# Last batch's epilogue: late feed-forward matmuls regrouped, bank of the late gates moved, vector order changed, more TensorE warm-up matmuls

A Trainium2 kernel in raw Bass, reviewed for correctness before it was run.

## The reference

~~~python
import numpy as np
import jax
import jax.numpy as jnp
def _softmax(x, axis=-1):
    return jax.nn.softmax(x, axis=axis)
def _gelu(x):
    return jax.nn.gelu(x, approximate=True)
def _silu(x):
    return jax.nn.silu(x)
def _sigmoid(x):
    return jax.nn.sigmoid(x)
def _layernorm(x, axis=-1, eps=1e-05):
    m = jnp.mean(x, axis=axis, keepdims=True)
    v = jnp.var(x, axis=axis, keepdims=True)
    return (x - m) / jnp.sqrt(v + eps)
def _scatter_add(tgt, idx, src, axis=0):
    return tgt.at[idx].add(src)
def _segment_sum(src, seg, n):
    return jax.ops.segment_sum(src, seg, n)
kernel_name = 'mk_perceiver_d1_seqx_r4_095fae'
def setup_inputs(seed: int=0):
    np.random.seed(seed)
    _w = jnp.asarray
    def _rec_inputs():
        import jax
        import jax.numpy as jnp
        _rk = jax.random.key(seed)
        x = -0.0002928 + 1 * jax.random.normal(jax.random.fold_in(_rk, 1), (4, 256, 256), jnp.float32)
        _lenS = 256 - jax.random.randint(jax.random.fold_in(_rk, 7), (4,), 0, max(1, 256 // 4) + 1, jnp.int32)
        _lenS2 = 4096 - jax.random.randint(jax.random.fold_in(_rk, 8), (4,), 0, max(1, 4096 // 4) + 1, jnp.int32)
        _ctx_1024P = jax.random.normal(jax.random.fold_in(_rk, 11), (4, 16, 256), jnp.float32)
        _ctx_1024c = jax.random.dirichlet(jax.random.fold_in(_rk, 511), 0.3 * jnp.ones((16,), jnp.float32), (4, 4096))
        _ctx_1024t = jnp.einsum('bsk,bkd->bsd', _ctx_1024c, _ctx_1024P)
        _ctx_1024t = _ctx_1024t * jax.lax.rsqrt(jnp.mean(jnp.square(_ctx_1024t)) + 1e-12) * 0.953939
        ctx_1024 = -1.39393e-06 + 0.999914 * (_ctx_1024t + 0.3 * jax.random.normal(jax.random.fold_in(_rk, 611), (4, 4096, 256), jnp.float32))
        return (x, ctx_1024)
    x, ctx_1024 = _rec_inputs()
    def _L0_xattn_setup():
        import jax, jax.numpy as jnp
        import numpy as np
        D_MODEL = 256
        N_HEADS = 16
        D_HEAD = D_MODEL // N_HEADS
        key = jax.random.key(seed)
        ks = jax.random.split(key, 11)
        B, T = (2, 512)
        s = 1.0 / np.sqrt(D_MODEL)
        return {'query': jax.random.normal(ks[0], (B, T, D_MODEL), dtype=jnp.float32), 'key': jax.random.normal(ks[1], (B, T, D_MODEL), dtype=jnp.float32), 'value': jax.random.normal(ks[2], (B, T, D_MODEL), dtype=jnp.float32), 'Wq': jax.random.normal(ks[3], (D_MODEL, D_MODEL), dtype=jnp.float32) * s, 'bq': jnp.zeros((D_MODEL,), dtype=jnp.float32), 'Wk': jax.random.normal(ks[4], (D_MODEL, D_MODEL), dtype=jnp.float32) * s, 'bk': jnp.zeros((D_MODEL,), dtype=jnp.float32), 'Wv': jax.random.normal(ks[5], (D_MODEL, D_MODEL), dtype=jnp.float32) * s, 'bv': jnp.zeros((D_MODEL,), dtype=jnp.float32), 'Wh': jax.random.normal(ks[6], (D_MODEL, D_MODEL), dtype=jnp.float32) * s, 'bh': jnp.zeros((D_MODEL,), dtype=jnp.float32)}
    _L0_xattn_all = _L0_xattn_setup()
    _L0_xattn_in = {k: v for k, v in _L0_xattn_all.items() if k in ('Wq', 'bq', 'Wk', 'bk', 'Wv', 'bv', 'Wh', 'bh')}
    del _L0_xattn_all
    def _L0_attn_setup():
        import jax, jax.numpy as jnp
        import numpy as np
        EMBED = 256
        HEADS = 16
        HD = EMBED // HEADS
        M = 32
        R = 2
        EPS = 1e-06
        C_CONST = 2.0 + EPS
        CHUNK = 128
        def _features(x, omega, quad_nodes, quad_weights):
            B, H, T, D = x.shape
            xn = x / jnp.maximum(jnp.linalg.norm(x, axis=-1, keepdims=True), 1e-12)
            proj = jnp.einsum('bhtd,rhdm->rbhtm', xn, omega)
            s = quad_nodes[:, None, None, None, None]
            sqrt_2s = jnp.sqrt(2.0 * jnp.maximum(s, 0.0))
            arg = jnp.clip(proj * sqrt_2s - s, -20.0, 20.0)
            feat = jnp.exp(arg) / np.sqrt(M).astype(np.float32)
            feat = feat * jnp.sqrt(jnp.maximum(quad_weights, 0.0))[:, None, None, None, None]
            return jnp.transpose(feat, (1, 2, 3, 0, 4)).reshape(B, H, T, R * M)
        key = jax.random.key(seed)
        ks = jax.random.split(key, 4)
        B, T = (2, 512)
        x = jax.random.normal(ks[0], (B, T, EMBED), jnp.float32)
        Wqkv = jax.random.normal(ks[1], (EMBED, 3 * EMBED), jnp.float32) * 0.02
        bqkv = jnp.zeros((3 * EMBED,), jnp.float32)
        Wout = jax.random.normal(ks[2], (EMBED, EMBED), jnp.float32) * 0.02
        bout = jnp.zeros((EMBED,), jnp.float32)
        omega = jax.random.normal(ks[3], (R, HEADS, HD, M), jnp.float32)
        nodes, weights = np.polynomial.laguerre.laggauss(R)
        quad_nodes = jnp.asarray(nodes / C_CONST, jnp.float32)
        quad_weights = jnp.asarray(weights * (C_CONST / 4.0), jnp.float32)
        return {'x': x, 'Wqkv': Wqkv, 'bqkv': bqkv, 'Wout': Wout, 'bout': bout, 'omega': omega, 'quad_nodes': quad_nodes, 'quad_weights': quad_weights}
    _L0_attn_all = _L0_attn_setup()
    _L0_attn_in = {k: v for k, v in _L0_attn_all.items() if k in ('Wqkv', 'bqkv', 'Wout', 'bout', 'omega', 'quad_nodes', 'quad_weights')}
    del _L0_attn_all
    def _L0_ffn_setup():
        import jax, jax.numpy as jnp
        import numpy as np
        DIM = 256
        HIDDEN = 768
        SCALE = 1.0 / 127.0
        def _dequant(w_int, dtype):
            return w_int.astype(dtype) * jnp.asarray(SCALE, dtype)
        key = jax.random.key(seed)
        k_x, k_g, k_u, k_d = jax.random.split(key, 4)
        x = jax.random.normal(k_x, (4, 512, DIM), dtype=jnp.float32)
        w_gate = jax.random.randint(k_g, (HIDDEN, DIM), -127, 128, dtype=jnp.int32)
        w_up = jax.random.randint(k_u, (HIDDEN, DIM), -127, 128, dtype=jnp.int32)
        w_down = jax.random.randint(k_d, (DIM, HIDDEN), -127, 128, dtype=jnp.int32)
        return {'x': x, 'w_gate': w_gate, 'w_up': w_up, 'w_down': w_down}
    _L0_ffn_all = _L0_ffn_setup()
    _L0_ffn_in = {k: v for k, v in _L0_ffn_all.items() if k in ('w_gate', 'w_up', 'w_down')}
    del _L0_ffn_all
    return {'x': x, 'ctx_1024': ctx_1024, 'L0_xattn_Wq': _L0_xattn_in['Wq'], 'L0_xattn_bq': _L0_xattn_in['bq'], 'L0_xattn_Wk': _L0_xattn_in['Wk'], 'L0_xattn_bk': _L0_xattn_in['bk'], 'L0_xattn_Wv': _L0_xattn_in['Wv'], 'L0_xattn_bv': _L0_xattn_in['bv'], 'L0_xattn_Wh': _L0_xattn_in['Wh'], 'L0_xattn_bh': _L0_xattn_in['bh'], 'L0_attn_Wqkv': _L0_attn_in['Wqkv'], 'L0_attn_bqkv': _L0_attn_in['bqkv'], 'L0_attn_Wout': _L0_attn_in['Wout'], 'L0_attn_bout': _L0_attn_in['bout'], 'L0_attn_omega': _L0_attn_in['omega'], 'L0_attn_quad_nodes': _L0_attn_in['quad_nodes'], 'L0_attn_quad_weights': _L0_attn_in['quad_weights'], 'L0_ffn_w_gate': _L0_ffn_in['w_gate'], 'L0_ffn_w_up': _L0_ffn_in['w_up'], 'L0_ffn_w_down': _L0_ffn_in['w_down']}
def reference(x, ctx_1024, L0_xattn_Wq, L0_xattn_bq, L0_xattn_Wk, L0_xattn_bk, L0_xattn_Wv, L0_xattn_bv, L0_xattn_Wh, L0_xattn_bh, L0_attn_Wqkv, L0_attn_bqkv, L0_attn_Wout, L0_attn_bout, L0_attn_omega, L0_attn_quad_nodes, L0_attn_quad_weights, L0_ffn_w_gate, L0_ffn_w_up, L0_ffn_w_down):
    import jax
    import jax.numpy as jnp
    def _L0_xattn_ref(query, key, value, Wq, bq, Wk, bk, Wv, bv, Wh, bh):
        import jax, jax.numpy as jnp
        import numpy as np
        D_MODEL = 256
        N_HEADS = 16
        D_HEAD = D_MODEL // N_HEADS
        B, T_src, _ = query.shape
        T_dst = key.shape[1]
        Q = query @ Wq.T + bq
        K = key @ Wk.T + bk
        V = value @ Wv.T + bv
        Q = Q.reshape(B, T_src, N_HEADS, D_HEAD).transpose(0, 2, 1, 3)
        K = K.reshape(B, T_dst, N_HEADS, D_HEAD).transpose(0, 2, 1, 3)
        V = V.reshape(B, T_dst, N_HEADS, D_HEAD).transpose(0, 2, 1, 3)
        dot = jnp.einsum('bhsd,bhtd->bhst', Q, K) / np.sqrt(D_HEAD)
        scores = jax.nn.softmax(dot, axis=-1)
        out = jnp.einsum('bhst,bhtd->bhsd', scores, V)
        out = out.reshape(B, T_src, D_MODEL)
        return out @ Wh.T + bh
    def _L0_attn_ref(x, Wqkv, bqkv, Wout, bout, omega, quad_nodes, quad_weights):
        import jax, jax.numpy as jnp
        import numpy as np
        EMBED = 256
        HEADS = 16
        HD = EMBED // HEADS
        M = 32
        R = 2
        EPS = 1e-06
        C_CONST = 2.0 + EPS
        CHUNK = 128
        def _features(x, omega, quad_nodes, quad_weights):
            B, H, T, D = x.shape
            xn = x / jnp.maximum(jnp.linalg.norm(x, axis=-1, keepdims=True), 1e-12)
            proj = jnp.einsum('bhtd,rhdm->rbhtm', xn, omega)
            s = quad_nodes[:, None, None, None, None]
            sqrt_2s = jnp.sqrt(2.0 * jnp.maximum(s, 0.0))
            arg = jnp.clip(proj * sqrt_2s - s, -20.0, 20.0)
            feat = jnp.exp(arg) / np.sqrt(M).astype(np.float32)
            feat = feat * jnp.sqrt(jnp.maximum(quad_weights, 0.0))[:, None, None, None, None]
            return jnp.transpose(feat, (1, 2, 3, 0, 4)).reshape(B, H, T, R * M)
        B, T, C = x.shape
        qkv = x @ Wqkv + bqkv
        q, k, v = jnp.split(qkv, 3, axis=-1)
        resh = lambda t: t.reshape(B, T, HEADS, HD).transpose(0, 2, 1, 3)
        q, k, v = (resh(q), resh(k), resh(v))
        qf = _features(q, omega, quad_nodes, quad_weights)
        kf = _features(k, omega, quad_nodes, quad_weights)
        Fd = R * M
        nc = T // CHUNK
        to_chunks = lambda t, last: t.reshape(B, HEADS, nc, CHUNK, last).transpose(2, 0, 1, 3, 4)
        qc = to_chunks(qf, Fd)
        kc = to_chunks(kf, Fd)
        vc = to_chunks(v, HD)
        def step(carry, inp):
            kv_state, k_state = carry
            q_ch, k_ch, v_ch = inp
            kv_prod = jnp.einsum('bhtf,bhtd->bhtfd', k_ch, v_ch)
            kv_cur = jnp.cumsum(kv_prod, axis=2) + kv_state[:, :, None]
            k_cur = jnp.cumsum(k_ch, axis=2) + k_state[:, :, None]
            ctx = jnp.einsum('bhtf,bhtfd->bhtd', q_ch, kv_cur)
            den = jnp.maximum(jnp.einsum('bhtf,bhtf->bht', q_ch, k_cur), 1e-06)
            out_ch = ctx / den[..., None]
            return ((kv_cur[:, :, -1], k_cur[:, :, -1]), out_ch)
        init = (jnp.zeros((B, HEADS, Fd, HD), jnp.float32), jnp.zeros((B, HEADS, Fd), jnp.float32))
        _, outs = jax.lax.scan(step, init, (qc, kc, vc))
        out = outs.transpose(1, 2, 0, 3, 4).reshape(B, HEADS, T, HD)
        out = out.transpose(0, 2, 1, 3).reshape(B, T, C)
        return out @ Wout + bout
    def _L0_ffn_ref(x, w_gate, w_up, w_down):
        import jax, jax.numpy as jnp
        import numpy as np
        DIM = 256
        HIDDEN = 768
        SCALE = 1.0 / 127.0
        def _dequant(w_int, dtype):
            return w_int.astype(dtype) * jnp.asarray(SCALE, dtype)
        wg = _dequant(w_gate, x.dtype)
        wu = _dequant(w_up, x.dtype)
        wd = _dequant(w_down, x.dtype)
        gate = jnp.einsum('bsd,hd->bsh', x, wg)
        up = jnp.einsum('bsd,hd->bsh', x, wu)
        h = jax.nn.silu(gate) * up
        return jnp.einsum('bsh,dh->bsd', h, wd)
    x = x + _L0_xattn_ref(_layernorm(x, axis=-1), ctx_1024, ctx_1024, L0_xattn_Wq, L0_xattn_bq, L0_xattn_Wk, L0_xattn_bk, L0_xattn_Wv, L0_xattn_bv, L0_xattn_Wh, L0_xattn_bh)
    x = x + _L0_attn_ref(_layernorm(x, axis=-1), L0_attn_Wqkv, L0_attn_bqkv, L0_attn_Wout, L0_attn_bout, L0_attn_omega, L0_attn_quad_nodes, L0_attn_quad_weights)
    x = x + _L0_ffn_ref(_layernorm(x, axis=-1), L0_ffn_w_gate, L0_ffn_w_up, L0_ffn_w_down)
    return x
_drawn_inputs = setup_inputs
def setup_inputs(seed=0):
    import zlib
    import numpy as np
    out = dict(_drawn_inputs(seed))
    spreads = {'L0_xattn_bq': (0.0, 0.284),
     'L0_xattn_bk': (0.0, 0.8),
     'L0_xattn_bv': (0.0, 0.1),
     'L0_xattn_bh': (0.0, 0.1),
     'L0_attn_bqkv': (0.0, 0.1),
     'L0_attn_bout': (0.0, 0.1)}
    factors = {'L0_attn_omega': 8.0, 'L0_attn_quad_nodes': 4.231, 'L0_attn_quad_weights': 5.546}
    for name, (base, spread) in spreads.items():
        noise = np.random.default_rng([zlib.crc32(name.encode()), seed]).standard_normal(out[name].shape)
        drawn = base * np.exp(spread * noise) if base else spread * noise
        out[name] = jnp.asarray(drawn.astype(out[name].dtype))
    for name, factor in factors.items():
        out[name] = (out[name] * factor).astype(out[name].dtype)
    return out
~~~

## The kernel before

This version passed the check below.

Parts that the change does not touch are left out, as marked.

~~~python
import concourse.bass as bass
from concourse import mybir
from contextlib import ExitStack
FP32 = mybir.dt.float32
FP32R = mybir.dt.float32r
BF16 = mybir.dt.bfloat16
INT32 = mybir.dt.int32
ALU = mybir.AluOpType
ACT = mybir.ActivationFunctionType
AX = mybir.AxisListType
B, S, D = 4, 256, 256
T = 4096
H = 16
DH = D // H
P = 128
CI = D // P
ST = S // P
CH = 512
NCH = T // CH
TT = CH // P
GH = 4
G = H // GH
STEPS = TT * G
PAIRS = TT // 2
QUAD = 2 * 2
M, R = 32, 2
F = R * M
HID = 768
HB = HID // P
EPS = 1e-5
ROOT_SEED, ROOT_STEPS = float(0x5F3759DF), 3
QUANT = 1.0 / 127.0
KEY_PART = (0, 0, 1)
QUERY_PART = (0, 1, 0)
SLOTS = len(KEY_PART)
HALF = H // CI
ROWS = P // 2
SHIFT = 2 * HALF
APART = SLOTS + 1
LAG = 2
NPROB = 4
AHEAD = 5
BANKS_ALONE = 3
BANKS_HEAD = 4
SAMPLE = 64
DEN_LEAST, DEN_MOST = 2.0 ** -40, 2.0 ** 40
VALUE_SLOTS = {3: 0, 5: 1}
KEY_SLOTS = {9: 0, 13: 1}
FIRST_KEYS = {1: 0, 4: 1}
FIRST_VALUES = {5: 0, 8: 1}
SPLIT_SLOT = 15
SETUP_STEP = 5 * STEPS
UNITS = {0: ("k", 0, 0), 1: ("k", 0, 1), 4: ("k", 1, 0), 5: ("k", 1, 1),
         8: ("v", 0, 0), 10: ("v", 1, 0), 12: ("v", 2, 0), 13: ("v", 3, 0)}
VECTOR_ONLY = ("ln0", "ln1", "ln2", "kbd0", "kbd1", "qcopy", "qcopy0", "fullmax", "o", "on", "o2n", "ss0", "ss1", "norm0", "norm1",
               *(f"gate{k}" for k in range(HB)))
HEAD = ["ln0", "ln0T", "q", "kbd0", "max0", "max1", "kbd1", "max2", "max3", "maxT"]
HEAD_FIRST = ["ln0", "ln0T", "q", "kbd0", "kbd1", "max0", "max1", "max2", "max3", "maxT"]
HEAD_GENERAL = ["ln0", "ln0T", "q", "qcopy0", "fullmax", "maxT", "qcopy"]
AT = {"o": 1, "on": 8, "yT": 12, "wh": 13, "ln1": 13, "ln1T": 19, "qk0": 20, "ss0": 20, "qk1": 22, "ss1": 22, "v": 24,
      "norm0": 26, "norm1": 27, "qkT0": 28, "qkT1": 30,
      "feat0": 38, "feat1": 42, "A0": 46, "A1": 48, "pv0": 52, "feat2": 54, "A2": 58, "A3": 62, "feat3": 64, "pv1": 66,
      "A4": 70, "A5": 74, "pv2": 76, "A6": 78, "A7": 80, "pv3": 84, "o2n": 92, "wout": 94, "ln2": 94,
      "ln2T": 99, "gu0": 100, "gate0": 101, "gu1": 102, "gate1": 103, "gu2": 104, "gate2": 105, "gu3": 106, "gate3": 107,
      "gu4": 110, "gate4": 111, "gu5": 120, "gate5": 121, "down": 124}
TAIL = list(AT)
HEAD_AT = {"ln0": 86, "ln0T": 92, "q": 98, "kbd0": 106, "max0": 108, "kbd1": 110, "max1": 112, "max2": 115,
           "max3": 116, "maxT": 118}
LATE = [f"{n}{k}" for k in range(HB) for n in ("gu", "gate")] + ["down"]
LAST_PRODUCTS = [*(f"late{k}" for k in range(HB)), "yT0", "yT1", "wh0", "wh1", "ln1T0", "ln1T1", "qk0", "qk1", "v", "late_down", "qkT0", "qkT1",
                 "feat0", "feat1", "A0", "A1", "feat2", "pv0", "A2", "A3", "feat3", "pv1", "A4", "A5", "pv2", "A6", "A7", "pv3",
                 "o2T0", "o2T1", "y2T0", "y2T1", "wout0", "wout1", "ln2T", "gu0", "gu1", "gu2", "gu3", "gu4", "gu5",
                 "down0", "down1"]
LAST_VECTOR = ["o0", *(f"{n}{k}" for k in range(4) for n in ("late", "late_gate")), "y0", "late4", "late_gate4", "y1",
               "late5", "late_gate5", "yT0", "var1", "xn1_0", "xn1_1", "ln1T0", "qk0", "qk1", "norm0", "norm1", "qkT0",
               "feat0", "feat1", "v", "A0", "A1", "feat2", "A2", "A3", "feat3", "A4", "A5", "A6", "A7", "o2T0", "o2T1", "y2T0",
               "var2", "xn2_0", "xn2_1", "ln2T", *(f"{n}{k}" for k in range(HB) for n in ("gu", "gate")), "out0", "out1"]
LAST_SCALAR = ["o1", *(f"late{k}" for k in range(HB)), "yT1", "ln1T1", "square0", "square1", "late_down", "qkT1", "feat0", "feat1", "A0", "A1", "pv0", "feat2", "A2", "A3",
               "pv1", "feat3", "A4", "A5", "pv2", "A6", "A7", "pv3", "y2T1", *(f"gu{k}" for k in range(HB))]
LAST_POOL = ["var1", "late_out", "feat0", "feat1", "feat2", "feat3", "var2"]
LAST_BANKS = [n for g in range(G) for n in (f"A{2 * g}", f"A{2 * g + 1}", f"pv{g}")]
FEATS = [f"feat{f}" for f in range(G)]
WIDE = FEATS + [f"A{p}" for p in range(H // 2)]
GATES = [f"gu{k}" for k in range(HB)]
WIDE_QUADS = {AT[n] // QUAD for n in WIDE}
ACT_BEHIND = {n: 1 - AT[n] % 2 if AT[n] // QUAD in WIDE_QUADS else QUAD - 1 - AT[n] % QUAD for n in FEATS}
ACT_BEHIND.update({n: (QUAD - 2 if AT[n] % QUAD < 2 else QUAD - 1) - AT[n] % QUAD for n in GATES})
NEEDS = {"maxT": "max3", "qk1": "ln1T", "v": "ln1T", "qkT0": "norm0", "qkT1": "norm1",
         **{n: "qkT1" for n in FEATS}, **{f"A{p}": "qkT1" for p in range(H // 2)},
         **{f"pv{g}": f"A{2 * g + 1}" for g in range(G)},
         **{f"gu{k}": f"gate{k - 2}" if k >= 2 else "ln2T" for k in range(HB)},
         **{f"max{n}": f"kbd{n // 2}" for n in range(4)}}
class Signals(dict):
    NAMES = ("ctx_in", "ctx_split",
             "k_proj", "v_proj",
             "k_out", "v_ready",
             "k_written",
             "scores", "exp_done", "pv_done",
             "mscores", "mreduced",
# ... lines 100 to 133 left out
class Interleaved(Signals):
    def __init__(self, sem, prefix):
        super().__init__(sem, prefix, HEAD)
        self.order = [(0, n) for n in HEAD_FIRST]
        for b in range(B):
            self.order += [(tail, n) for step in range(BS) for tail, n in stages_of(b, step)]
        self.rank = {}
        for kind, (per_head, per_tail) in self.stages.items():
# ... lines 142 to 157 left out
BS = NCH * STEPS
STACKED = 16 * SLOTS
Q_STACKED = 16 * SLOTS
# ... lines 161 to 164 left out
def perceiver(nc, x, ctxT, wqT, bq, wkT, bk, wvT, bv, whT, bh, wqkv, bqkv, wout, bout,
              omega, nodes, weights, wgT, wuT, wdT, out):
    ctx = ExitStack()
    with ctx:
        def sb(name, shape, dt=FP32):
            return ctx.enter_context(nc.sbuf_tensor(name, shape, dt))
        def sem(name):
            return ctx.enter_context(nc.semaphore(name))
        def scratch(name, shape, dt):
            return nc.dram_tensor(name, shape, dt, kind="Internal").ap()
# ... lines 175 to 250 left out
        ps_s = [ctx.enter_context(nc.psum_tensor(f"ps_s{i}", [P, 1024], FP32)) for i in range(2)]
        ps_o = ctx.enter_context(nc.psum_tensor("ps_o", [P, 1024], FP32))
        ps_pa = ctx.enter_context(nc.psum_tensor("ps_pa", [P, 1024], FP32))
        ps_p, ps_a = ps_pa[:, 0:512], ps_pa[:, 512:1024]
        wk_in, wq_in, wv_in, b_in, late_in, om_in, i_in, w_ready = (
            sem(n) for n in ("wk_in", "wq_in", "wv_in", "b_in", "late_in", "om_in", "i_in", "w_ready"))
        b_turned, bv_in, wq_turned = sem("b_turned"), sem("bv_in"), sem("wq_turned")
        setup_dve, setup_pool, setup_pow = sem("setup_dve"), sem("setup_pool"), sem("setup_pow")
        hot_made, hot_rows, hot_in = sem("hot_made"), sem("hot_rows"), sem("hot_in")
        judged = sem("judged")
        fast = Interleaved(sem, "f_")
        general = Signals(sem, "g_", HEAD_GENERAL)
        last_product, last_vector, last_scalar, last_pool, o_in_last, x_last = (
            sem(n) for n in ("l_product", "l_vector", "l_scalar", "l_pool", "o_in_last", "x_last"))
        def product_of(name):
            return last_product, LAST_PRODUCTS.index(name) + 1
        def vector_of(name):
            return last_vector, LAST_VECTOR.index(name) + 1
        def scalar_of(name):
            return last_scalar, LAST_SCALAR.index(name) + 1
        def pool_of(name):
            return last_pool, LAST_POOL.index(name) + 1
        halves = [ps[:, k * 512:(k + 1) * 512] for ps in (ps_s[0], ps_s[1], ps_o) for k in range(2)]
        def last_wide(name):
            if name in FEATS:
                return ps_s[FEATS.index(name) % 2]
            return (ps_o, ps_pa)[LAST_BANKS.index(name) % 2]
        def late_bank(k):
            return (halves[0], halves[1], ps_p)[k % 3]
        def last_gate_bank(k):
            return halves[(0, 1, 4, 5)[k % 4]]
        block = ctx.enter_context(nc.Block())
        def looped_passes(eng, body, p0=0):
            body(p0, 0, p0 // 2, True, False)
            with eng.Fori(0, NCH // 2 - 1) as c:
                body(c * 2 + (p0 + 1), 1, c + p0 // 2, False, False)
                body(c * 2 + (p0 + 2), 0, c + (p0 // 2 + 1), False, False)
            body(p0 + NCH - 1, 1, p0 // 2 + NCH // 2 - 1, False, True)
        def bank_of(c, name, clock, alone):
            if not alone or name == "down":
                return ps_pa[:, :] if name in WIDE else ps_a
            if alone == "head":
                k = c.bank(clock, name) % BANKS_HEAD
                return ps_s[k // 2][:, k % 2 * 512:(k % 2 + 1) * 512]
            bank = (ps_s[0], ps_s[1], ps_o)[c.bank(clock, name) % BANKS_ALONE]
            return bank[:, :] if name in WIDE else bank[:, 0:512]
        def by_dims(rows):
            return rows.rearrange("p (a h d) -> p a d h", h=HALF, d=DH)
        def by_heads(w):
            return w[:, :, :].rearrange("p i (j d h) -> p (i j) d h", j=CI, d=DH)
        def keys_bank(q, j):
            return ps_a if (q, j) in ((0, 1), (1, 0), (1, 1), (2, 0)) else ps_p
        def head_of(b):
            return (b, b - 1, False)
# ... lines 305 to 321 left out
        def _(sp):
# ... lines 323 to 424 left out
            for b in range(B):
                for p in range(NCH):
# ... lines 427 to 453 left out
                    if b and b < B - 1 and p == AT["down"] // STEPS:
                        store(fast, tail_of(b - 1), b - 1)
            sp.wait_ge(*vector_of("o0"))
            sp.wait_ge(*scalar_of("o1"))
            for j in range(CI):
# ... lines 459 to 465 left out
            for t in range(ST):
                sp.wait_ge(*vector_of(f"out{t}"))
                sp.dma_start(out[B - 1, t * P:(t + 1) * P, :], y[:, t, :]).then_inc(fast["stored"], 16)
            sp.wait_ge(fast["stored"], (B + 1) * 16)
# ... lines 470 to 511 left out
        def _(pe):
            mm = nc.tensor.matmul
            unit_out, wide_out = [None], [0]
            def project(c, unit, q, par, bank=ps_p):
                kind, j, part = unit
                hi, lo = ctx_hi[par], ctx_lo[par]
# ... lines 518 to 659 left out
            def down_part(c, k, bank, clock=None):
# ... lines 661 to 665 left out
                return last
            def warm(bank, count):
                for _ in range(count):
                    mm(bank[:, 0:P], ident[:, :], ident[:, :], start=True, stop=True)
# ... lines 670 to 719 left out
            def fast_values(n):
                b, q, s = n // BS, n // STEPS, n % STEPS
                if b and n % BS == 0:
                    pe.wait_ge(fast["operand"], fast.at("operand", tail_of(b - 1), "o"))
                value_product(fast, n, s, q % 2, q % NCH == 0, q % NCH == NCH - 1, q * TT + s // G)
# ... lines 725 to 742 left out
            pe.wait_ge(setup_pool, 4)
            warm(ps_s[1], 10)
            pe.wait_ge(b_in, 32)
            pe.wait_ge(setup_dve, 2)
            mm(ps_s[1][:, 512:512 + 2 * CI], ident_heads, b_rows[:, :], start=True, stop=True).then_inc(b_turned, 1)
            warm(ps_s[1], 5)
            for j in range(CI):
                project_keys(0, j)
            products(fast, ["ln0T"], head_of(0), "head")
            pe.wait_ge(wq_turned, 1)
            products(fast, ["q"], head_of(0), "head")
            warm(ps_p, 10)
            products(fast, ["max0", "max1", "max2", "max3", "maxT"], head_of(0), "head")
            pe.wait_ge(setup_dve, 3)
            project_values(0, 0)
            warm(ps_a, 3)
            for b in range(B):
                for p in range(NCH):
# ... lines 761 to 763 left out
                        pe.wait_ge(fast["q_shift"], (b + 1) * 16)
                    if p == 0 and b == 1:
                        pe.wait_ge(late_in, 16 * 22)
                        pe.wait_ge(w_ready, 1)
                    if q < 2:
                        pe.wait_ge(hot_in, 16 * (q + 1))
                    pe.wait_ge(fast["k_stacked"][p % 2], (q // 2 + 1) * STACKED)
                    for s in range(0, STEPS, QUAD):
                        n = q * STEPS + s
                        if b and (p * STEPS + s) // QUAD in WIDE_QUADS:
                            for half in (0, 2):
                                for t in (0, 1):
                                    fast_scores(b, q, s + half + t)
                                for t in (0, 1):
                                    fast_slot(b, p, s + half + t)
                                values_up_to(n + half)
                        else:
                            for t in (0, 1):
                                fast_scores(b, q, s + t)
                            values_up_to(n)
                            for t in (2, 3):
                                fast_scores(b, q, s + t)
                            for t in range(QUAD):
                                fast_slot(b, p, s + t)
            values_up_to(B * BS)
            def turn_rows(bank, t, rows):
                for i in range(CI):
                    last = nc.tensor.transpose(bank[:, i * P:(i + 1) * P], rows[:, t, i * P:(i + 1) * P], ident[:, :])
                return last
            def rows_by(bank, t, w, n, col=0):
                for k in range(CI):
                    last = mm(bank[:, 0:n], xT[:, k, t * P:(t + 1) * P], w[:, k, col:col + n], start=k == 0, stop=k == CI - 1)
                return last
            def last_features(f):
                bank = last_wide(f"feat{f}")
                for i in range(2):
                    for e in range(2):
                        at, pair = e * 512 + i * S, 2 * f + e
                        rows32 = slice(pair % 4 * 32, pair % 4 * 32 + 32)
                        last = mm(bank[:, at:at + S], om_sb[rows32, pair // 4, :], qkT[rows32, 2 * i + pair // 4, :],
                                  start=True, stop=True, skip_group_check=True)
                last.then_inc(last_product, 1)
            def last_pairs(n):
                f, bank = n // 2, last_wide(f"A{n}")
                for first, at in ((0, 0), (P, S)):
                    for e in range(2):
                        rows64 = slice(e * ROWS, (e + 1) * ROWS)
                        last = mm(bank[:, e * 512 + at:e * 512 + at + S - first], kfeat[rows64, f % 2, n % 2, first:first + P],
                                  feat[rows64, f % 2, n % 2, 0, first:S], start=True, stop=True, skip_group_check=True)
                last.then_inc(last_product, 1)
            def last_values(g):
                pe.wait_ge(*vector_of(f"A{2 * g + 1}"))
                pe.wait_ge(*scalar_of(f"A{2 * g + 1}"))
                bank = last_wide(f"pv{g}")
# ... lines 818 to 823 left out
            def last_gates(k):
                if k >= 4:
                    pe.wait_ge(*vector_of(f"gu{k - 4}"))
                bank = last_gate_bank(k)
                for i, w in enumerate((wg_r, wu_r)):
# ... lines 829 to 833 left out
            def last_down(k):
                pe.wait_ge(*vector_of(f"gate{k}"))
                for t in range(ST):
                    for part in range(2):
                        last = mm((ps_p, ps_a)[t][:, 0:D], last_part(k, part)[:, t * P:(t + 1) * P], wd_r[:, k, :],
                                  start=k + part == 0, stop=k + part == HB)
                    if k == HB - 1:
                        last.then_inc(last_product, 1)
            def late_gates(k):
                if k >= 3:
                    pe.wait_ge(*vector_of(f"late{k - 3}"))
                bank = late_bank(k)
                for i, w in enumerate((wg_r, wu_r)):
                    for n in range(CI):
                        for part in range(2):
                            last = mm(bank[:, i * S:(i + 1) * S], w[:, n, k * P:(k + 1) * P],
                                      x_parts[part][:, n, :], start=n + part == 0, stop=n + part == CI)
                last.then_inc(last_product, 1)
            def late_down(k):
                for t in range(ST):
                    last = mm(ps_p[:, t * D:(t + 1) * D], hid[:, k, t * P:(t + 1) * P], wd_r[:, k, :].bitcast(FP32),
                              start=k + t == 0, stop=k == HB - 1, skip_group_check=True)
                if k == HB - 1:
                    last.then_inc(last_product, 1)
            pe.wait_ge(fast["operand"], fast.at("operand", tail_of(B - 2), "ln2T"))
            for k in range(HB):
                late_gates(k)
            for t in range(ST):
                pe.wait_ge(*vector_of(f"y{t}"))
                turn_rows(halves[2 + t], t, y).then_inc(last_product, 1)
            for t in range(ST):
                pe.wait_ge(*(scalar_of("yT1") if t else vector_of("yT0")))
                rows_by(halves[4 + t], t, wh_sb, D).then_inc(last_product, 1)
            pe.wait_ge(judged, 1)
            nc.tensor.transpose(ps_a[0:1, 0:P], den_ok[:, 0:1], ident[:, :]).then_inc(judged, 1)
            pe.wait_ge(*vector_of(f"late_gate{HB - 1}"))
            for k in range(HB // 2):
                late_down(k)
            for t in range(ST):
                pe.wait_ge(*vector_of(f"xn1_{t}"))
                turn_rows(halves[2 + t], t, xn).then_inc(last_product, 1)
            for t in range(ST):
                pe.wait_ge(*(scalar_of("ln1T1") if t else vector_of("ln1T0")))
                rows_by(halves[t], t, wqkv_sb, 2 * D).then_inc(last_product, 1)
            pe.wait_ge(judged, 3)
            for t in range(ST):
                last = rows_by(ps_a[:, t * D:(t + 1) * D], t, wqkv_sb, D, 2 * D)
            last.then_inc(last_product, 1)
            for k in range(HB // 2, HB):
                late_down(k)
            warm(ps_o, 4)
            for t in range(ST):
                pe.wait_ge(*vector_of(f"norm{t}"))
                for i in range(4):
                    last = nc.tensor.transpose(halves[2 + t][:, i * P:(i + 1) * P], qk[:, t, i * P:(i + 1) * P], ident[:, :])
                last.then_inc(last_product, 1)
            pe.wait_ge(*vector_of("qkT0"))
            pe.wait_ge(*scalar_of("qkT1"))
            for f in range(2):
                last_features(f)
            warm(ps_o, 10)
            pe.wait_ge(*vector_of("v"))
            for g in range(G):
                pe.wait_ge(*pool_of(f"feat{g}"))
                last_pairs(2 * g)
                if g:
                    pe.wait_ge(*scalar_of(f"pv{g - 1}"))
                if g == 0:
                    pe.wait_ge(*scalar_of("late_down"))
                last_pairs(2 * g + 1)
                if g + 2 < G:
                    pe.wait_ge(*vector_of(f"feat{g}"))
                    last_features(g + 2)
                if g == G - 1:
                    for t in range(ST):
                        for k in range(G - 1):
                            nc.tensor.transpose(halves[t][:, k * P:(k + 1) * P], o_sb[:, k, t * P:(t + 1) * P], ident[:, :])
                last_values(g)
            pe.wait_ge(*scalar_of(f"pv{G - 1}"))
            for t in range(ST):
                k = G - 1
                nc.tensor.transpose(halves[t][:, k * P:(k + 1) * P], o_sb[:, k, t * P:(t + 1) * P], ident[:, :]
                                    ).then_inc(last_product, 1)
            warm(ps_p, 3)
            for t in range(ST):
                pe.wait_ge(*vector_of(f"o2T{t}"))
                turn_rows(halves[2 + t], t, y).then_inc(last_product, 1)
            for t in range(ST):
                pe.wait_ge(*(scalar_of("y2T1") if t else vector_of("y2T0")))
                rows_by(halves[4 + t], t, wout_sb, D).then_inc(last_product, 1)
            warm(ps_p, 7)
            for t in range(ST):
                pe.wait_ge(*vector_of(f"xn2_{t}"))
                for i in range(CI):
                    last = nc.tensor.transpose(halves[2][:, i * S + t * P:i * S + (t + 1) * P], xn[:, t, i * P:(i + 1) * P],
                                               ident[:, :])
            last.then_inc(last_product, 1)
            warm(ps_p, 4)
            pe.wait_ge(*vector_of("ln2T"))
            for k in range(HB):
                last_gates(k)
                if k >= 2:
                    last_down(k - 2)
            for k in (HB - 2, HB - 1):
                last_down(k)
            pe.wait_ge(judged, 3)
            with pe.If(pe.value_load(verdict_int[0:1, 0:1]) < 1):
# ... lines 941 to 947 left out
                with pe.Fori(0, B) as b:
                    products(c, ["ln0T", "q"], head_general(b))
                    def maximum_pass(p, par, half, first, last_chunk):
                        pe.wait_ge(c["k_stacked"][par], (b * NCH + half) * STACKED + STACKED)
                        if first:
                            pe.wait_ge(c["q_shift"], b * 32 + 16)
                        q, n0 = b * (2 * NCH) + p, b * BS + p * STEPS
                        for s in range(STEPS):
                            t, hp = s // (H // 2), s % (H // 2)
# ... lines 957 to 970 left out
                    def general_attend(p, par, half, first, last_chunk):
                        attend_pass(c, b, b * (2 * NCH) + p, b * BS + (p - NCH) * STEPS,
                                    b * (NCH * TT) + (p - NCH) * TT, b * NCH + half, par, first, last_chunk,
                                    not last_chunk)
# ... lines 975 to 977 left out
        def _(pool):
# ... lines 979 to 1039 left out
            def last_power(name):
                pool.wait_ge(*vector_of(name))
                pool.tensor_tensor(rstd[:, :], veps[:, :], half_power[:, :], ALU.pow).then_inc(last_pool, 1)
            last_power("var1")
            pool.wait_ge(*scalar_of("late_down"))
            pool.tensor_tensor(xs[:, :, :], xs[:, :, :], y[:, :, :], ALU.add).then_inc(last_pool, 1)
            for f in range(G):
# ... lines 1047 to 1059 left out
        def _(act):
# ... lines 1061 to 1098 left out
            def last_corner(n):
                act.wait_ge(*vector_of(f"A{n}"))
                bank = last_wide(f"A{n}")
                nc.scalar.activation(amat[:, n % 2 * 2:n % 2 * 2 + 2, P:S],
                                     bank[:, :].rearrange("p (e k) -> p e k", e=2)[:, :, P:S], ACT.Copy
                                     ).then_inc(last_scalar, 1)
            def last_exponential(f):
                every = feat[:, f % 2, :, :, :].rearrange("p b c s -> p (b c s)")
                act.wait_ge(*vector_of(f"feat{f}"))
                nc.scalar.activation(every, every, ACT.Exp, bias=node_neg[:, :]).then_inc(last_scalar, 1)
            act.wait_ge(fast["pv_done"], B * BS)
            nc.scalar.activation(o_sb[:, G // 2:G, :], ps_o[:, 512:1024].rearrange("p (g s) -> p g s", s=S), ACT.Copy
                                 ).then_inc(last_scalar, 1)
            act.wait_ge(*vector_of("o0"))
            act.wait_ge(*scalar_of("o1"))
            for j in range(CI, GH):
                write_heads(act, fast, j)
            for k in range(HB):
                act.wait_ge(*product_of(f"late{k}"))
                if k >= 2:
                    act.wait_ge(*vector_of(f"late_gate{k - 2}"))
                bank = late_bank(k)
                nc.scalar.activation(gate_e[:, k % 2, :], bank[:, 0:S], ACT.Tanh, scale=QUANT / 2)
# ... lines 1122 to 1124 left out
            for t in range(ST):
                act.wait_ge(*vector_of(f"qk{t}"))
                nc.scalar.activation(feat[:, 0, t, :, :].rearrange("p c s -> p (c s)"), qk[:, t, :], ACT.Square
                                     ).then_inc(last_scalar, 1)
            act.wait_ge(*product_of("late_down"))
            nc.scalar.activation(y[:, :, :], ps_p.rearrange("p (t d) -> p t d", t=ST), ACT.Copy, scale=QUANT ** 3 / 2
                                 ).then_inc(last_scalar, 1)
# ... lines 1132 to 1144 left out
            for k in range(HB):
                act.wait_ge(*product_of(f"gu{k}"))
                if k >= 2:
                    act.wait_ge(*vector_of(f"gate{k - 2}"))
                bank = last_gate_bank(k)
                nc.scalar.activation(gate_e[:, k % 2, :], bank[:, 0:S], ACT.Tanh, scale=QUANT / 2)
# ... lines 1151 to 1160 left out
        def _(dve):
# ... lines 1162 to 1166 left out
            def split_ctx(c, q, par):
                dve.wait_ge(c["ctx_in"], q * 16 + 16)
                cut(ctx_hi[par][:, :, :], ctx_lo[par][:, :, :], ctx_raw[:, :, :]).then_inc(c["ctx_split"], 1)
            def keys_out(c, q, j, bank=ps_p):
                dve.wait_ge(c["k_proj"], q * 2 + (j + 1))
                if j == 0 and not (isinstance(q, int) and q == 0):
# ... lines 1173 to 1241 left out
            def stage(c, name, clock, alone=False):
# ... lines 1243 to 1315 left out
                elif name == "o":
                    dve.wait_ge(c["pv_done"], tails * BS + (BS + (NPROB if c is general else 0)))
                    last = v.tensor_copy(o_sb[:, :, :], ps_o[:, :].rearrange("p (g s) -> p g s", g=G))
                elif name == "on":
# ... lines 1320 to 1415 left out
            def setup_tail():
# ... lines 1417 to 1429 left out
                for k in range(CI):
                    v.tensor_copy(wu_r[:, k, :], wu_int[k])
                for k, part in zip((0, HB - CI), wd_int):
                    v.tensor_copy(wd_r[:, k:k + part.shape[1], :], part)
                dve.drain()
# ... lines 1435 to 1464 left out
            def last_norm(product, var):
                for t in range(ST):
                    dve.wait_ge(*product_of(f"{product}{t}"))
                    v.tensor_tensor(xh[:, t, :], xh[:, t, :], halves[4 + t][:, 0:D], ALU.add)
                    dve.drain()
                    v.bn_stats(stats[:, t, :], xh[:, t, :])
# ... lines 1471 to 1483 left out
            def last_masks(n):
                dve.wait_ge(*product_of(f"A{n}"))
                blocks = last_wide(f"A{n}")[:, :].rearrange("p (e b k) -> p e b k", e=2, k=P)
                into = amat[:, n % 2 * 2:n % 2 * 2 + 2, :].rearrange("p e (b k) -> p e b k", k=P)
                v.tensor_tensor(into[:, :, 0:3:2, :], blocks[:, :, 0:3:2, :],
                                causal[:, 0:P].unsqueeze(1).unsqueeze(1).to_broadcast([P, 2, 2, P]), ALU.mult
                                ).then_inc(last_vector, 1)
            dve.wait_ge(fast["pv_done"], B * BS)
            v.tensor_copy(o_sb[:, 0:G // 2, :], ps_o[:, 0:512].rearrange("p (g s) -> p g s", s=S)).then_inc(last_vector, 1)
            dve.wait_ge(x_last, 16)
            add_bias(bh_sb)
            def late_gate(k):
                dve.wait_ge(*scalar_of(f"late{k}"))
                v.tensor_tensor(hid[:, k, :], up[:, k % 2, :], late_bank(k)[:, 0:S], ALU.mult).then_inc(last_vector, 1)
                dve.drain()
                v.scalar_tensor_tensor(hid[:, k, :], gate_e[:, k % 2, :], 1.0, hid[:, k, :], ALU.add, ALU.mult
                                       ).then_inc(last_vector, 1)
            for k in range(4):
                late_gate(k)
            dve.wait_ge(fast["stored"], (B - 2) * 16)
            for t, landed in enumerate(((fast["o_in"], (B - 1) * (16 * ST) + 16), (o_in_last, 16))):
                dve.wait_ge(*landed)
                v.reciprocal(rden[:, t, :], o_rows[:, t, DH, :])
                dve.drain()
                scaled_rows(t).then_inc(last_vector, 1)
                late_gate(4 + t)
            last_columns("yT0", halves[2])
            check_rows()
            dve.sem_inc(judged, 1)
            last_norm("wh", "var1")
            dve.wait_ge(judged, 2)
            v.tensor_reduce(verdict[:, :], ps_a[0:1, 0:P], AX.X, ALU.min)
            dve.drain()
            v.tensor_copy(verdict_int[:, :], verdict[:, :]).then_inc(judged, 1)
            last_columns("ln1T0", halves[2])
            for t in range(ST):
                dve.wait_ge(*product_of(f"qk{t}"))
                v.tensor_tensor(qk[:, t, :], halves[t], bqkv_sb[:, 0:2 * D], ALU.add).then_inc(last_vector, 1)
                if t == 0:
                    add_bias(bout_sb)
            for t in range(ST):
                dve.wait_ge(*scalar_of(f"square{t}"))
                v.tensor_reduce(ss[:, t, :], feat[:, 0, t, :, :].rearrange("p c s -> p (c s)").rearrange("p (h d) -> p h d", d=DH),
                                AX.X, ALU.add)
            every, roots = (a[:, :, :].rearrange("p t h -> p (t h)") for a in (ss, rnorm))
            dve.drain()
            v.tensor_scalar(every, every, 1e-24, None, ALU.max)
            dve.drain()
            inverse_root(roots, every, feat[:, 1, 0, 0, 0:ST * 2 * H])
            dve.drain()
            for t in range(ST):
                qk3 = qk[:, t, :].rearrange("p (h d) -> p h d", d=DH)
                v.tensor_tensor(qk3, qk3, rnorm[:, t, :].unsqueeze(2).to_broadcast([P, 2 * H, DH]), ALU.mult
                                ).then_inc(last_vector, 1)
            dve.wait_ge(*product_of("qkT0"))
            v.tensor_copy(qkT[:, :, 0:P], halves[2].rearrange("p (i s) -> p i s", i=4)).then_inc(last_vector, 1)
            for f in range(2):
                last_clip(f)
            dve.wait_ge(*product_of("v"))
            v.tensor_tensor(v1[:, :, :, 0:DH], ps_a.rearrange("p (t h d) -> p t h d", t=ST, d=DH),
                            bqkv_sb[:, 2 * D:3 * D].rearrange("p (h d) -> p h d", h=H).unsqueeze(1).to_broadcast([P, ST, H, DH]),
                            ALU.add).then_inc(last_vector, 1)
# ... lines 1546 to 1552 left out
            for t in range(ST):
                dve.wait_ge(*product_of(f"o2T{t}"))
                normalise(halves[t], t, 1e-6).then_inc(last_vector, 1)
                dve.drain()
            last_columns("y2T0", halves[2])
            last_norm("wout", "var2")
            dve.wait_ge(*product_of("ln2T"))
            cut(x_parts[0], x_parts[1], halves[2].rearrange("p (i s) -> p i s", i=CI)).then_inc(last_vector, 1)
            for k in range(HB):
                dve.wait_ge(*scalar_of(f"gu{k}"))
                v.tensor_tensor(hid[:, k, :], up[:, k % 2, :], last_gate_bank(k)[:, 0:S], ALU.mult).then_inc(last_vector, 1)
# ... lines 1564 to 1566 left out
                if k >= HALF // 2:
                    dve.wait_ge(*product_of(f"gu{HB - 1}"))
                cut(last_part(k, 0), last_part(k, 1), hid[:, k, :]).then_inc(last_vector, 1)
            for t in range(ST):
                dve.wait_ge(*product_of(f"down{t}"))
                v.scalar_tensor_tensor(y[:, t, :], (ps_p, ps_a)[t][:, 0:D], QUANT ** 3 / 2, xh[:, t, :], ALU.mult, ALU.add
                                       ).then_inc(last_vector, 1)
            dve.wait_ge(judged, 3)
            with dve.If(dve.value_load(verdict_int[0:1, 0:1]) < 1):
                dve.wait_ge(fast["landed"], 1)
                c = general
                v.memset(ps_o[:, :], 0.0)
                dve.drain()
                dve.sem_inc(c["k_out"], 1)
# ... lines 1581 to 1586 left out
                with dve.Fori(0, B) as b:
                    for name in ("ln0", "ln0T", "q", "qcopy0"):
                        stage(c, name, head_general(b))
                    def maximum_pass(p, par, half, first, last_chunk):
                        q, n0 = b * (2 * NCH) + p, b * BS + p * STEPS
                        for s in range(STEPS):
                            t, hp = s // (H // 2), s % (H // 2)
# ... lines 1594 to 1597 left out
                            if s in UNITS:
# ... lines 1599 to 1601 left out
                                if kind == "v" and last_chunk:
                                    values_out(c, b * (NCH * TT), j, 1 - par, b * BS)
                        split_ctx(c, q + 2, par)
                    looped_passes(dve, maximum_pass)
# ... lines 1606 to 1620 left out
def kernel(**inputs):
# ... lines 1622 to 1637 left out
    aps = [nc.dram_tensor(k, a.shape, mybir.dt.from_np(a.dtype), kind="ExternalInput").ap()
           for k, a in arrays.items()]
    out = nc.dram_tensor("out", (B, S, D), FP32, kind="ExternalOutput").ap()
# ... lines 1641 to 1644 left out
~~~

## The change

The change shortens the tail after the last attention step. The late gates alternate over `halves[0]`, `halves[1]` and `ps_a`, so `ps_p` is free for the late down projection to start early, in pieces of three, two and one. VectorE normalises `y` and copies `yT0` before the last two late gates, so the output projection starts sooner. Dummy matmuls fill the idle spans on TensorE so that its clock stays at the full rate.

~~~diff
--- before.py
+++ after.py
@@ -70,10 +70,10 @@
 LAST_PRODUCTS = [*(f"late{k}" for k in range(HB)), "yT0", "yT1", "wh0", "wh1", "ln1T0", "ln1T1", "qk0", "qk1", "v", "late_down", "qkT0", "qkT1",
                  "feat0", "feat1", "A0", "A1", "feat2", "pv0", "A2", "A3", "feat3", "pv1", "A4", "A5", "pv2", "A6", "A7", "pv3",
                  "o2T0", "o2T1", "y2T0", "y2T1", "wout0", "wout1", "ln2T", "gu0", "gu1", "gu2", "gu3", "gu4", "gu5",
                  "down0", "down1"]
-LAST_VECTOR = ["o0", *(f"{n}{k}" for k in range(4) for n in ("late", "late_gate")), "y0", "late4", "late_gate4", "y1",
-               "late5", "late_gate5", "yT0", "var1", "xn1_0", "xn1_1", "ln1T0", "qk0", "qk1", "norm0", "norm1", "qkT0",
+LAST_VECTOR = ["o0", *(f"{n}{k}" for k in range(4) for n in ("late", "late_gate")), "y0", "y1", "yT0",
+               "late4", "late_gate4", "late5", "late_gate5", "var1", "xn1_0", "xn1_1", "ln1T0", "qk0", "qk1", "norm0", "norm1", "qkT0",
                "feat0", "feat1", "v", "A0", "A1", "feat2", "A2", "A3", "feat3", "A4", "A5", "A6", "A7", "o2T0", "o2T1", "y2T0",
                "var2", "xn2_0", "xn2_1", "ln2T", *(f"{n}{k}" for k in range(HB) for n in ("gu", "gate")), "out0", "out1"]
 LAST_SCALAR = ["o1", *(f"late{k}" for k in range(HB)), "yT1", "ln1T1", "square0", "square1", "late_down", "qkT1", "feat0", "feat1", "A0", "A1", "pv0", "feat2", "A2", "A3",
                "pv1", "feat3", "A4", "A5", "pv2", "A6", "A7", "pv3", "y2T1", *(f"gu{k}" for k in range(HB))]
@@ -275,9 +275,9 @@
             if name in FEATS:
                 return ps_s[FEATS.index(name) % 2]
             return (ps_o, ps_pa)[LAST_BANKS.index(name) % 2]
         def late_bank(k):
-            return (halves[0], halves[1], ps_p)[k % 3]
+            return (halves[0], halves[1], ps_a)[k % 3]
         def last_gate_bank(k):
             return halves[(0, 1, 4, 5)[k % 4]]
         block = ctx.enter_context(nc.Block())
         def looped_passes(eng, body, p0=0):
@@ -784,8 +784,10 @@
                             for t in (2, 3):
                                 fast_scores(b, q, s + t)
                             for t in range(QUAD):
                                 fast_slot(b, p, s + t)
+                            if n + QUAD > B * BS - 6 * QUAD:
+                                warm(ps_a, 5)
             values_up_to(B * BS)
             def turn_rows(bank, t, rows):
                 for i in range(CI):
                     last = nc.tensor.transpose(bank[:, i * P:(i + 1) * P], rows[:, t, i * P:(i + 1) * P], ident[:, :])
@@ -857,19 +859,25 @@
                     last.then_inc(last_product, 1)
             pe.wait_ge(fast["operand"], fast.at("operand", tail_of(B - 2), "ln2T"))
             for k in range(HB):
                 late_gates(k)
+            pe.wait_ge(*vector_of("late3"))
+            for k in range(3):
+                pe.wait_ge(*vector_of(f"late_gate{k}"))
+                late_down(k)
             for t in range(ST):
                 pe.wait_ge(*vector_of(f"y{t}"))
                 turn_rows(halves[2 + t], t, y).then_inc(last_product, 1)
             for t in range(ST):
                 pe.wait_ge(*(scalar_of("yT1") if t else vector_of("yT0")))
                 rows_by(halves[4 + t], t, wh_sb, D).then_inc(last_product, 1)
+            pe.wait_ge(*vector_of(f"late{HB - 1}"))
             pe.wait_ge(judged, 1)
             nc.tensor.transpose(ps_a[0:1, 0:P], den_ok[:, 0:1], ident[:, :]).then_inc(judged, 1)
-            pe.wait_ge(*vector_of(f"late_gate{HB - 1}"))
-            for k in range(HB // 2):
+            for k in (3, 4):
+                pe.wait_ge(*vector_of(f"late_gate{k}"))
                 late_down(k)
+            warm(ps_o[:, 512:1024], 2)
             for t in range(ST):
                 pe.wait_ge(*vector_of(f"xn1_{t}"))
                 turn_rows(halves[2 + t], t, xn).then_inc(last_product, 1)
             for t in range(ST):
@@ -878,11 +886,11 @@
             pe.wait_ge(judged, 3)
             for t in range(ST):
                 last = rows_by(ps_a[:, t * D:(t + 1) * D], t, wqkv_sb, D, 2 * D)
             last.then_inc(last_product, 1)
-            for k in range(HB // 2, HB):
-                late_down(k)
-            warm(ps_o, 4)
+            pe.wait_ge(*vector_of(f"late_gate{HB - 1}"))
+            late_down(HB - 1)
+            warm(ps_o, 18)
             for t in range(ST):
                 pe.wait_ge(*vector_of(f"norm{t}"))
                 for i in range(4):
                     last = nc.tensor.transpose(halves[2 + t][:, i * P:(i + 1) * P], qk[:, t, i * P:(i + 1) * P], ident[:, :])
@@ -1505,10 +1513,11 @@
                 dve.wait_ge(*landed)
                 v.reciprocal(rden[:, t, :], o_rows[:, t, DH, :])
                 dve.drain()
                 scaled_rows(t).then_inc(last_vector, 1)
-                late_gate(4 + t)
             last_columns("yT0", halves[2])
+            for k in range(4, HB):
+                late_gate(k)
             check_rows()
             dve.sem_inc(judged, 1)
             last_norm("wh", "var1")
             dve.wait_ge(judged, 2)
~~~

## The check

The check is the build for the chip, then a run in the instruction-level simulator with its race detector on. The run must end, and the outputs must be finite and agree with the reference within bounds. The ways it can end:

A. it passes
B. a data race: two accesses to the same memory (SBUF, PSUM or DRAM) that nothing orders, a PSUM bank conflict among them
C. a semaphore race: a wait that different increments can meet, or an increment or clear that is not ordered with a wait and can change what the wait sees
D. deadlock or hang: instructions wait on each other for ever, whether the build finds the cycle, the simulator stops, or the run times out
E. NaN or inf turns up in an output or on the way
F. wrong values: finite, but they differ from the reference by more than the check allows
G. a read of memory that was never written or still holds another tile's data, or an access out of bounds
H. the build refuses the kernel: no space, an operand or instruction that the hardware rules do not allow, or a check of the builder such as low-precision accumulation
I. the chip stops the program with an error

## The review, before the run

**`last_vector` order.** VectorE now issues o0 (1), late0 to late_gate3 (2–9), y0 (10), y1 (11), yT0 (12), late4 (13), late_gate4 (14), late5 (15), late_gate5 (16), then var1 (17). The edited list has the same order. Safe.

**`last_product` order.** PE issues late0–5 (1–6), yT (7, 8), wh (9, 10), ln1T, qk and v. It then issues `late_down(HB - 1)`, the only late_down that increments. This matches `LAST_PRODUCTS`. Safe.

**Deadlock.** Before yT0, PE waits for late3 and late_gate0–2 (at most 8), all before y0 on VectorE. ACT's late5 waits for late_gate3 (9). late_gate(4) and late_gate(5) need only ACT work whose products PE issued earlier. The judged wait follows wh on PE, and `last_norm("wh", …)` follows `dve.sem_inc(judged, 1)`. No cycle.

**`ps_p`.** Only late_down uses it in this stretch. `start=k + t == 0` clears the bank once, and the second half of k=0 then overwrites on clear bits. The pieces 0–2, 3–4 and 5 accumulate, with no other matmul in that bank between them. The projections' readers are done before the last value products. Safe.

**`ps_a` as late bank.** late_gates(2) follows the wait for the ln2T operand. late_gates(5) waits for late2. The den_ok transpose would overwrite late5's bank, but the new `pe.wait_ge(*vector_of(f"late{HB - 1}"))` covers it. The v product waits for judged 3. Safe.

**`halves[1]`.** VectorE's late4 read now comes later. The next writer, qk1, waits for ln1T, which follows it. Safe.

**`gate_e` and `up`.** Slots 0 and 1 hold late4 and late5. ACT's next write is gu0, far behind ln2T. Safe.

**`warm(ps_a, 5)` in the main loop.** It runs for n = 488 to 508, steps 104–124 of the last batch. The last visible reader of `ps_a` is ln2T at step 99, as the late stages are deferred. No wait names that operand before the warm-up. Ordering has to come through later VectorE evacuations of `ps_p` that PE awaits in the projection slots. Those lines are not shown, so this is plausible but not proven.

**`warm(ps_o[:, 512:1024], 2)`.** This place deserves the least trust. `warm` writes `bank[:, 0:P]`, here `ps_o[:, 512:640]`. `halves[5]` is `ps_o[:, 512:1024]`, and PE has just put wh1 there with `rows_by(halves[4 + t], t, wh_sb, D)`, columns 0–255. Its reader is VectorE in `last_norm("wh", "var1")`: `v.tensor_tensor(xh[:, t, :], xh[:, t, :], halves[4 + t][:, 0:D], ALU.add)` with t = 1.

Between wh1 and the warm-up, PE waits for late5 (15), judged 1, late_gate3 (9) and late_gate4 (14). The read of `halves[5]` comes after late_gate5 (16) and after the increment that makes judged 1, and before xn1_1 (19). PE's first wait past that read is xn1_0 or xn1_1, which comes after the warm-up.

So after the judged increment both engines run free. VectorE does an add, a drain and statistics for t = 0, then the add for t = 1. PE does one transpose, four late_down matmuls, then the overwrite. Only speed decides who is first, and no semaphore orders them.

They share a bank and all four quadrants, so an overlap is also the collision that the Trainium skill's page "PSUM — Partial Sum Buffer" describes. If PE wins, columns 0–127 of wh1 become identity rows and the residual is wrong. A detector that goes by ordering reports the pair even if the read happens first.

The later `warm(ps_o, 18)` writes `halves[4]` after xn1 was awaited, and wout comes later on PE. Safe.

**Build and numerics.** Shapes and dtypes are those of existing calls. The reordering leaves the sums in the same k order.

Chances: A 6%, B 88%, C 1%, D 1%, E 0.5%, F 2%, G 0.5%, H 0.5%, I 0.5%.

Forecast: B

## The result

The version failed with a data race.

~~~text
PsumBankConflict: PSUM bank conflict (core 0): PE WRITE(ps_pa) and the earlier DVE READ(ps_pa) both use PSUM bank 7, partitions 0-31, and nothing orders them: the earlier instruction is DVE instruction #607 and engine PE is only synchronized with DVE instructions through #605. Two engines may not access one 2048-byte PSUM bank within the same 32-partition quadrant at the same time, reads included and whether or not their bytes overlap (here partitions 0-127 on DVE and 0-127 on PE): the bank is one single-ported RAM per partition and the hardware does not arbitrate. On trn2 the NEFF runs to completion and NRT reports TRAINIUM_NC_ERROR_TYPE_PSUM_COLLISION (NRT_EXEC_COMPLETED_WITH_ERR, code 1004), a colliding read can return corrupted data and a colliding Activation or DVE write is mostly dropped; measured for every pairing of a PE write, an Activation read or write and a DVE read or write in one block, clean across quadrants and across banks. Order the two with a semaphore wait, or put them on different banks. (neuron-cc's scheduler fences such pairs, in a pass concourse does not run; Tile serializes the accesses to each PSUM bank.)
Prior Instruction I-14274 : DVE TensorTensor out=[dt.float32r@x_lo_set:[[512, 128], [1, 512]]] in=[dt.float32@ps_pa_set+512:[[1024, 128], [1, 512]], dt.float32@x_hi_set:[[512, 128], [1, 512]]] op=AluOpType.subtract  update:S[f_operand]++1
Current Instruction I-8138 :  PE Matmult out=[dt.float32@ps_pa_set+512:[[1024, 128], [1, 128]]] in=[dt.float32@ident_set:[[128, 128], [1, 128]], dt.float32@ident_set:[[128, 128], [1, 128]]] start_tensor_calc=True stop_tensor_calc=True tile_size=(128, 128) tile_position=(0, 0) 
~~~

## The repair

A later version passed the same check. Against the failing version:

~~~diff
--- before.py
+++ after.py
@@ -780,18 +780,19 @@
                         else:
                             for t in (0, 1):
                                 fast_scores(b, q, s + t)
                             values_up_to(n)
                             for t in (2, 3):
                                 fast_scores(b, q, s + t)
                             for t in range(QUAD):
                                 fast_slot(b, p, s + t)
                             if n + QUAD > B * BS - 6 * QUAD:
+                                pe.wait_ge(fast["operand"], fast.at("operand", tail_of(B - 2), "ln2T"))
                                 warm(ps_a, 5)
             values_up_to(B * BS)
             def turn_rows(bank, t, rows):
                 for i in range(CI):
                     last = nc.tensor.transpose(bank[:, i * P:(i + 1) * P], rows[:, t, i * P:(i + 1) * P], ident[:, :])
                 return last
             def rows_by(bank, t, w, n, col=0):
                 for k in range(CI):
                     last = mm(bank[:, 0:n], xT[:, k, t * P:(t + 1) * P], w[:, k, col:col + n], start=k == 0, stop=k == CI - 1)
@@ -870,19 +871,19 @@
             for t in range(ST):
                 pe.wait_ge(*(scalar_of("yT1") if t else vector_of("yT0")))
                 rows_by(halves[4 + t], t, wh_sb, D).then_inc(last_product, 1)
             pe.wait_ge(*vector_of(f"late{HB - 1}"))
             pe.wait_ge(judged, 1)
             nc.tensor.transpose(ps_a[0:1, 0:P], den_ok[:, 0:1], ident[:, :]).then_inc(judged, 1)
             for k in (3, 4):
                 pe.wait_ge(*vector_of(f"late_gate{k}"))
                 late_down(k)
-            warm(ps_o[:, 512:1024], 2)
+            warm(halves[0], 2)
             for t in range(ST):
                 pe.wait_ge(*vector_of(f"xn1_{t}"))
                 turn_rows(halves[2 + t], t, xn).then_inc(last_product, 1)
             for t in range(ST):
                 pe.wait_ge(*(scalar_of("ln1T1") if t else vector_of("ln1T0")))
                 rows_by(halves[t], t, wqkv_sb, 2 * D).then_inc(last_product, 1)
             pe.wait_ge(judged, 3)
             for t in range(ST):
                 last = rows_by(ps_a[:, t * D:(t + 1) * D], t, wqkv_sb, D, 2 * D)
~~~

## Which parts matter

Each of these was run through the same check:

- only the part of the repair at lines 789 to 789 (from `warm(ps_a, 5)`) of the failing version: failed with a data race ("PsumBankConflict: PSUM bank conflict (core 0): DVE READ(ps_o) and the earlier PE WRITE(ps_o) both use PSUM bank 5, partitions 0-31, and nothing orders them: the earlier instruction is PE instruction #5900 and engine DVE is only synchronized with PE instructions through #5893. Two engines may not access one 2048-byte PSUM bank within the same 32-partition quadrant at the same time, reads included and whether or not their bytes overlap (here partitions 0-127 on PE and 0-127 on DVE): the bank is one single-ported RAM per partition and the hardware does not ")
- only the part of the repair at lines 879 to 879 (from `warm(ps_o[:, 512:1024], 2)`) of the failing version: failed with a data race, as before

## Why

**First conflict, the one reported.** The change adds a dummy matmul to the step loop:

`if n + QUAD > B * BS - 6 * QUAD:` / `warm(ps_a, 5)`

`B * BS` is 512, so the condition holds for n = 488 to 508. Those are six groups, steps 104 to 124 of the last batch. `warm` writes `bank[:, 0:P]`, and `ps_a` is `ps_pa[:, 512:1024]`. This matches the tool's Matmult: output `ps_pa_set+512`, 128 columns, both inputs `ident_set`.

The prior instruction is a VectorE subtract that reads 512 columns at `ps_pa_set+512`, writes `x_lo_set` and increments `f_operand`. That fits the second instruction of the cut of stage `ln2T`, which `AT` places at step 99 and whose bank is `ps_a`. The repair, which names that stage's operand, agrees.

TensorE issued the transposes for ln2T into `ps_a` and went on to step 104. No wait before the warm-up told it that VectorE had finished the cut. The tool says so in numbers: the read is DVE instruction #607, and PE knows of DVE only through #605. The wait that would have ordered the two,

`pe.wait_ge(fast["operand"], fast.at("operand", tail_of(B - 2), "ln2T"))`,

was already in the program, but after the loop, in front of `late_gates`.

**Second conflict, hidden behind the first.** `warm(ps_o[:, 512:1024], 2)` writes `halves[5]`. TensorE has just put wh1 there. `last_norm("wh", "var1")` reads it with `halves[4 + t][:, 0:D]` at t = 1. The waits between are late5, judged 1, late_gate3 and late_gate4. All of them can be met before that read.

With only the new wait added, the run failed on this pair: a DVE read and an earlier PE write in bank 5. `warm(ps_o, 18)` writes columns 0–127 of `ps_o`, the other bank.

The tool's numbers fit. After wh1's last matmul come one transpose, four `late_down` matmuls and two warm-up matmuls. If each call counts as one instruction and waits as none, #5893 is the end of wh1 and #5900 the second warm-up. The numbering itself is not shown.

**The repair.** The part runs show that both edits are needed. The bank change alone left a data race, and the wait alone exposed the second one.

- The added `pe.wait_ge` names the increment carried by the racing subtract itself, so the write starts after the read has completed. The passing run shows that it does not stall; by `AT`, the transposes that ln2T needs come earlier on TensorE.
- `warm(halves[0], 2)` moves the dummy write to a bank whose last visible readers, those of late gate 3, finish before late_gate3, which TensorE has awaited. Its next writer is qk0, on TensorE itself.

Both edits order or separate the accesses, so they cure the fault. The new `LAST_VECTOR` order, `ps_a` as a late bank, the regrouped `late_down` calls and `warm(ps_o, 18)` remain in the passing version, so none of them needed a change.

**Not settled.** Which of the six groups raised the report is not shown. Neither is the work of `fast_slot`, which would tell what #605 was.

## On a chip

Yes, it could. The Trainium skill's page "PSUM — Partial Sum Buffer" records that a TensorE write overlapping a VectorE read of one bank and quadrant raises an error (status 1004) and gives mostly wrong reads. By the code, a warm-up that ran before the read would also put identity rows over columns 0–127 of ln2T's transposed rows or of wh1; whether the timing on a chip reaches either case is not shown.

## The review in hindsight

The letter was right, and the place it trusted least, `warm(ps_o[:, 512:1024], 2)`, is a real race: the run with only the wait repaired failed there, on the pair the review named. The write came first, an order the review had left open.

It was not the first failure. On `warm(ps_a, 5)` the review found the reader (ln2T at step 99), the writer (step 104 onward) and that "No wait names that operand before the warm-up". It then let the place go with "plausible but not proven", supposing that later evacuations of `ps_p` would order the two. That supposition rested on lines left out, so it could not be closed either way.

One visible line spoke against it. The wait for the ln2T operand stands after the loop, before `late_gates`, so the added matmuls come ahead of the only shown wait on TensorE that names that cut.

## What to carry to other kernels

A dummy matmul that only keeps TensorE busy is a full PSUM write: its bank needs, on the 32-partition quadrants it writes, a completed last reader and no accumulation group still open, and the columns it writes no live result, just as for a real product with `start=True`. For each one, name the last access (read or write) of that bank by another engine and find the wait earlier in TensorE's own stream that covers it; a wait placed later does not help. When a first conflict is repaired, check every other dummy write too, since the checker stopped at the first here and a second lay behind it.
